# Two-pair staging of the query/key split parts between the Scalar and Vector engines and the DMA to DRAM

A Trainium2 kernel in raw Bass, reviewed for correctness before it was run.

## The reference

~~~python
import numpy as np
import jax
import jax.numpy as jnp
def _softmax(x, axis=-1):
    return jax.nn.softmax(x, axis=axis)
def _gelu(x):
    return jax.nn.gelu(x, approximate=True)
def _silu(x):
    return jax.nn.silu(x)
def _sigmoid(x):
    return jax.nn.sigmoid(x)
def _layernorm(x, axis=-1, eps=1e-05):
    m = jnp.mean(x, axis=axis, keepdims=True)
    v = jnp.var(x, axis=axis, keepdims=True)
    return (x - m) / jnp.sqrt(v + eps)
def _scatter_add(tgt, idx, src, axis=0):
    return tgt.at[idx].add(src)
def _segment_sum(src, seg, n):
    return jax.ops.segment_sum(src, seg, n)
kernel_name = 'mk_seq_preln_d1_jaxref_r4_e858f2'
def setup_inputs(seed: int=0):
    np.random.seed(seed)
    _w = jnp.asarray
    def _L0_attn_setup():
        import jax, jax.numpy as jnp
        import numpy as np
        B, S, DIN, DOUT, H, KVH = (2, 512, 256, 256, 16, 16)
        HD = DOUT // H
        CB = 16
        CS = 16
        SB = 8
        TOPK = 2
        WIN = 64
        SCALE = 1.0 / np.sqrt(HD)
        def _rope(x, hd):
            b, s, d = x.shape
            xh = x.reshape(b, s, d // hd, hd)
            half = hd // 2
            inv = 1.0 / 10000.0 ** (jnp.arange(half, dtype=jnp.float32) * 2.0 / hd)
            ang = jnp.arange(s, dtype=jnp.float32)[:, None] * inv[None, :]
            cos = jnp.cos(ang)[None, :, None, :]
            sin = jnp.sin(ang)[None, :, None, :]
            x1, x2 = (xh[..., 0::2], xh[..., 1::2])
            out = jnp.stack([x1 * cos - x2 * sin, x1 * sin + x2 * cos], axis=-1)
            return out.reshape(b, s, d)
        def _masked_softmax(scores, mask):
            s = jnp.where(mask, scores, -jnp.inf)
            m = jnp.max(s, axis=-1, keepdims=True)
            m = jnp.where(jnp.isfinite(m), m, jnp.zeros_like(m))
            e = jnp.exp(s - m)
            den = jnp.sum(e, axis=-1, keepdims=True)
            return jnp.where(den > 0, e / jnp.where(den > 0, den, 1.0), jnp.zeros_like(e))
        key = jax.random.key(seed)
        ks = jax.random.split(key, 12)
        sc_in = 1.0 / np.sqrt(DIN)
        sc_out = 1.0 / np.sqrt(DOUT)
        return {'x': jax.random.normal(ks[0], (B, S, DIN), jnp.float32), 'Wq': jax.random.normal(ks[1], (DIN, DOUT), jnp.float32) * sc_in, 'Wk': jax.random.normal(ks[2], (DIN, KVH * HD), jnp.float32) * sc_in, 'Wv': jax.random.normal(ks[3], (DIN, KVH * HD), jnp.float32) * sc_in, 'Wo': jax.random.normal(ks[4], (DOUT, DOUT), jnp.float32) * sc_out, 'bo': jnp.zeros((DOUT,), jnp.float32), 'wk_comp': jax.random.normal(ks[5], (CB,), jnp.float32), 'wv_comp': jax.random.normal(ks[6], (CB,), jnp.float32), 'pe': jax.random.normal(ks[7], (CB, KVH * HD), jnp.float32), 'Wg': jax.random.normal(ks[8], (DIN, 3), jnp.float32) * sc_in, 'bg': jnp.zeros((3,), jnp.float32)}
    _L0_attn_in = _L0_attn_setup()
    def _L0_ffn_setup():
        import jax, jax.numpy as jnp
        import numpy as np
        B, S, K, N = (8, 2048, 256, 256)
        key = jax.random.key(seed)
        k1, k2, k3, k4 = jax.random.split(key, 4)
        x = jax.random.normal(k1, (B, S, K), dtype=jnp.float32)
        CB = jnp.clip(jnp.round(jax.random.normal(k2, (N, K), dtype=jnp.float32) * 42.0), -127.0, 127.0)
        SCB = jax.random.uniform(k3, (N,), dtype=jnp.float32, minval=0.5, maxval=2.0)
        bias = jax.random.normal(k4, (N,), dtype=jnp.float32) * 0.02
        return {'x': x, 'CB': CB, 'SCB': SCB, 'bias': bias}
    _L0_ffn_in = _L0_ffn_setup()
    _d = {'L0_attn_x': _L0_attn_in['x'], 'L0_attn_Wq': _L0_attn_in['Wq'], 'L0_attn_Wk': _L0_attn_in['Wk'], 'L0_attn_Wv': _L0_attn_in['Wv'], 'L0_attn_Wo': _L0_attn_in['Wo'], 'L0_attn_bo': _L0_attn_in['bo'], 'L0_attn_wk_comp': _L0_attn_in['wk_comp'], 'L0_attn_wv_comp': _L0_attn_in['wv_comp'], 'L0_attn_pe': _L0_attn_in['pe'], 'L0_attn_Wg': _L0_attn_in['Wg'], 'L0_attn_bg': _L0_attn_in['bg'], 'L0_ffn_CB': _L0_ffn_in['CB'], 'L0_ffn_SCB': _L0_ffn_in['SCB'], 'L0_ffn_bias': _L0_ffn_in['bias']}
    _x0 = _d['L0_attn_x']
    _d['L0_attn_x'] = jax.random.normal(jax.random.fold_in(jax.random.key(seed), 1), (8, 1024, 256), dtype=_x0.dtype)
    del _x0
    return _d
def reference(L0_attn_x, L0_attn_Wq, L0_attn_Wk, L0_attn_Wv, L0_attn_Wo, L0_attn_bo, L0_attn_wk_comp, L0_attn_wv_comp, L0_attn_pe, L0_attn_Wg, L0_attn_bg, L0_ffn_CB, L0_ffn_SCB, L0_ffn_bias):
    def _L0_attn_ref(x, Wq, Wk, Wv, Wo, bo, wk_comp, wv_comp, pe, Wg, bg):
        import jax, jax.numpy as jnp
        import numpy as np
        B, S, DIN, DOUT, H, KVH = (2, 512, 256, 256, 16, 16)
        HD = DOUT // H
        CB = 16
        CS = 16
        SB = 8
        TOPK = 2
        WIN = 64
        SCALE = 1.0 / np.sqrt(HD)
        def _rope(x, hd):
            b, s, d = x.shape
            xh = x.reshape(b, s, d // hd, hd)
            half = hd // 2
            inv = 1.0 / 10000.0 ** (jnp.arange(half, dtype=jnp.float32) * 2.0 / hd)
            ang = jnp.arange(s, dtype=jnp.float32)[:, None] * inv[None, :]
            cos = jnp.cos(ang)[None, :, None, :]
            sin = jnp.sin(ang)[None, :, None, :]
            x1, x2 = (xh[..., 0::2], xh[..., 1::2])
            out = jnp.stack([x1 * cos - x2 * sin, x1 * sin + x2 * cos], axis=-1)
            return out.reshape(b, s, d)
        def _masked_softmax(scores, mask):
            s = jnp.where(mask, scores, -jnp.inf)
            m = jnp.max(s, axis=-1, keepdims=True)
            m = jnp.where(jnp.isfinite(m), m, jnp.zeros_like(m))
            e = jnp.exp(s - m)
            den = jnp.sum(e, axis=-1, keepdims=True)
            return jnp.where(den > 0, e / jnp.where(den > 0, den, 1.0), jnp.zeros_like(e))
        b, s, _ = x.shape
        q = _rope(x @ Wq, HD)
        k = _rope(x @ Wk, HD)
        v = x @ Wv
        nb = (s - CB) // CS + 1
        kb = k[:, :nb * CS].reshape(b, nb, CB, -1) + pe[None, None]
        vb = v[:, :nb * CS].reshape(b, nb, CB, -1) + pe[None, None]
        ck = jnp.einsum('bnkd,k->bnd', kb, wk_comp)
        cv = jnp.einsum('bnkd,k->bnd', vb, wv_comp)
        q4 = q.reshape(b, s, H, HD).transpose(0, 2, 1, 3)
        k4 = k.reshape(b, s, KVH, HD).transpose(0, 2, 1, 3)
        v4 = v.reshape(b, s, KVH, HD).transpose(0, 2, 1, 3)
        ck4 = ck.reshape(b, nb, KVH, HD).transpose(0, 2, 1, 3)
        cv4 = cv.reshape(b, nb, KVH, HD).transpose(0, 2, 1, 3)
        sc = jnp.einsum('bhsd,bhnd->bhsn', q4, ck4) * SCALE
        comp_mask = (jnp.arange(nb) + 1) * CS <= jnp.arange(s)[:, None]
        a_comp = _masked_softmax(sc, comp_mask[None, None])
        out_comp = jnp.einsum('bhsn,bhnd->bhsd', a_comp, cv4).transpose(0, 2, 1, 3).reshape(b, s, DOUT)
        imp = sc.mean(axis=(1, 2))
        _, top_idx = jax.lax.top_k(imp, TOPK)
        pos = (top_idx * CS)[:, :, None] + jnp.arange(SB)[None, None, :]
        pos = pos.reshape(b, TOPK * SB)
        valid = pos < s
        posc = jnp.minimum(pos, s - 1)
        sel_k = jnp.take_along_axis(k, posc[..., None], axis=1) * valid[..., None]
        sel_v = jnp.take_along_axis(v, posc[..., None], axis=1) * valid[..., None]
        M = TOPK * SB
        ks4 = sel_k.reshape(b, M, KVH, HD).transpose(0, 2, 1, 3)
        vs4 = sel_v.reshape(b, M, KVH, HD).transpose(0, 2, 1, 3)
        ss = jnp.einsum('bhsd,bhmd->bhsm', q4, ks4) * SCALE
        causal_sel = jnp.arange(s)[None, :, None] >= pos[:, None, :]
        a_sel = _masked_softmax(ss, (causal_sel & valid[:, None, :])[:, None])
        out_sel = jnp.einsum('bhsm,bhmd->bhsd', a_sel, vs4).transpose(0, 2, 1, 3).reshape(b, s, DOUT)
        sw = jnp.einsum('bhsd,bhtd->bhst', q4, k4) * SCALE
        rows = jnp.arange(s)[:, None]
        cols = jnp.arange(s)[None, :]
        wmask = (cols <= rows) & (cols > rows - WIN)
        a_win = _masked_softmax(sw, wmask[None, None])
        out_win = jnp.einsum('bhst,bhtd->bhsd', a_win, v4).transpose(0, 2, 1, 3).reshape(b, s, DOUT)
        g = jax.nn.softmax(x @ Wg + bg, axis=-1)
        out = g[..., 0:1] * out_comp + g[..., 1:2] * out_sel + g[..., 2:3] * out_win
        return out @ Wo + bo
    def _L0_ffn_ref(x, CB, SCB, bias):
        import jax, jax.numpy as jnp
        import numpy as np
        B, S, K, N = (8, 2048, 256, 256)
        out = jnp.einsum('bsk,nk->bsn', x, CB)
        out = out * (SCB * (1.0 / 127.0)) + bias
        return out
    x = L0_attn_x
    x = x + _L0_attn_ref(_layernorm(x, axis=-1), L0_attn_Wq, L0_attn_Wk, L0_attn_Wv, L0_attn_Wo, L0_attn_bo, L0_attn_wk_comp, L0_attn_wv_comp, L0_attn_pe, L0_attn_Wg, L0_attn_bg)
    x = x + _L0_ffn_ref(_layernorm(x, axis=-1), L0_ffn_CB, L0_ffn_SCB, L0_ffn_bias)
    return x
_drawn_inputs = setup_inputs
def setup_inputs(seed=0):
    import zlib
    import numpy as np
    out = dict(_drawn_inputs(seed))
    spreads = {'L0_attn_bo': (0.0, 0.1), 'L0_attn_bg': (0.0, 0.597)}
    factors = {'L0_ffn_bias': 22.42}
    for name, (base, spread) in spreads.items():
        noise = np.random.default_rng([zlib.crc32(name.encode()), seed]).standard_normal(out[name].shape)
        drawn = base * np.exp(spread * noise) if base else spread * noise
        out[name] = jnp.asarray(drawn.astype(out[name].dtype))
    for name, factor in factors.items():
        out[name] = (out[name] * factor).astype(out[name].dtype)
    return out
~~~

## The kernel before

This version passed the check below.

Parts that the change does not touch are left out, as marked.

~~~python
import numpy as np
import concourse.bass as bass
from concourse import mybir
from contextlib import ExitStack
F32 = mybir.dt.float32
BF16 = mybir.dt.bfloat16
F16 = mybir.dt.float16
U32 = mybir.dt.uint32
ALU = mybir.AluOpType
ACT = mybir.ActivationFunctionType
AX = mybir.AxisListType
ds = bass.ds
P = 128
B, S, D = 8, 1024, 256
H, HD = 16, 16
T = S // P
PAIRS = T // 2
DC = D // P
NB = S // 16
NSEL = 16
WIN = 64
NCS = NB + NSEL
KW = P + WIN
U = 4
NU = H // U
VC = HD + 1
V_COLS = (slice(0, VC), slice(VC, VC + HD), slice(VC + HD, VC + 2 * HD))
VPC = VC + 2 * HD
EARLY, LATE = slice(0, H - U), slice(H - U, H)
OC = 3 * VC
NP1 = 3 * D + 3
Q_PARTS = (0, 0, 0, 1, 1, 2)
K_PARTS = (0, 1, 2, 0, 1, 0)
NSLOT = len(Q_PARTS)
KR_ROWS = NSLOT * HD
MASKED = -1e30
LEAST = 1e29
EPS = 1e-5
P_BIAS = 11 * float(np.log(2.0))
def shape_constants():
    p = np.arange(P)
    t = np.arange(T)
    def bits(a):
        return (np.ascontiguousarray(a, np.float32).view(np.uint32) >> 16).astype(np.uint16)
    j = np.arange(KW) - WIN
    ok = (j[None, :] <= p[:, None]) & (j[None, :] > p[:, None] - WIN)
# ... lines 47 to 53 left out
    pick_w = np.zeros((P, H, KW))
    for part in range(3):
        for h in range(H):
            pick_w[part * H + h, h, :] = 1.0
    for k in range(WIN):
        pick_w[WIN + k, :, P + k] = 1.0
# ... lines 60 to 63 left out
    pick_cs = np.zeros((P, H, NCS))
    for part in range(3):
        for h in range(H):
            pick_cs[part * H + h, h, :NB] = 1.0
            pick_cs[48 + part * H + h, h, NB:] = 1.0
    cs_mask_cols = np.zeros((P, S))
    cs_mask_cols[:NB] = np.where((n[:, None] + 1) * 16 <= q[None, :], 0.0, MASKED)
# ... lines 71 to 73 left out
    }
    half = HD // 2
    inv = (1.0 / 10000.0 ** (np.arange(half, dtype=np.float32) * np.float32(2.0) / np.float32(HD))).astype(np.float32)
    ang = np.arange(S, dtype=np.float32)[:, None] * inv[None, :]
    cos = np.repeat(np.cos(ang), 2, axis=1)
# ... lines 79 to 93 left out
    }
    return (
        {k: np.ascontiguousarray(bits(v).reshape(P, -1)) for k, v in b16.items()},
        {k: np.ascontiguousarray(v.astype(np.float32).reshape(v.shape[0], -1)) for k, v in f32.items()},
    )
def build(nc, x, Wq, Wk, Wv, Wo, bo, wk_comp, wv_comp, pe_, Wg, bg, CB, SCB, bias, consts, out):
    ctx = ExitStack()
    with ctx:
        def sb(name, shape, dt=F32):
            return ctx.enter_context(nc.sbuf_tensor(name, shape, dt))
        def sem(name):
            return ctx.enter_context(nc.semaphore(name))
# ... lines 106 to 131 left out
        bg_all = sb("bg_all", [P, 3])
        wk_col = sb("wk_col", [P, 1])
        wv_col = sb("wv_col", [P, 1])
        wk_all = sb("wk_all", [P, NB // 4])
        pe_key = sb("pe_key", [P, 2])
        weighted_k = sb("weighted_k", [P, D])
        gather = sb("gather", [P, T, NCS])
        minus_half = sb("minus_half", [P, 1])
        p_bias = sb("p_bias", [P, 1])
        x_in = sb("x_in", [P, T, D])
        bn6 = sb("bn6", [P, 2, 2, 6])
        mean_var = sb("mean_var", [P, 2, 2, 2])
        var_eps = sb("var_eps", [P, 2, 2])
        rstd = sb("rstd", [P, 2, 2])
        xn = sb("xn", [P, 2, D])
        xnT = sb("xnT", [P, 2, DC, P])
        qk = sb("qk", [P, 2, 2 * D])
        rope_s = sb("rope_s", [P, 2, 2 * D])
        roped = sb("roped", [P, 2, 2 * D])
        rest = sb("rest", [P, 2, 4, P])
        shared = sb("shared", [P, 6144])
        parts = shared[:, 0:3 * 4 * P].bitcast(BF16).rearrange("p (a c s) -> p a c s", a=3, c=4)
        taken = [0]
        def part_of_shared(rows, *shape):
            n = int(np.prod(shape))
            a = shared[0:rows, taken[0]:taken[0] + n]
            taken[0] += n
            names = "abc"[:len(shape)]
            return a.rearrange(f"p ({' '.join(names)}) -> p {' '.join(names)}", **dict(zip(names, shape)))
        k_tok = sb("k_tok", [P, T, D])
        attn = k_tok
        q_sums = sb("q_sums", [P, T, 2])
        values = sb("values", [P, T, D])
        v_rest = sb("v_rest", [P, T, D])
        v_parts = sb("v_parts", [P, T, H, VPC], BF16)
        gate = sb("gate", [P, T, 3])
        q_stack = sb("q_stack", [KR_ROWS, H, S], BF16)
        k_stack = sb("k_stack", [KR_ROWS, H, WIN + S], BF16)
        cs_stack = sb("cs_stack", [KR_ROWS, H, NCS], BF16)
        ck = sb("ck", [P, 2, NCS])
        ck_rest = sb("ck_rest", [P, 2, NCS])
        ck_parts = sb("ck_parts", [P, 3, 2, NCS], BF16)
        q_sum = sb("q_sum", [P, 2])
# ... lines 175 to 188 left out
        neg_parts = sb("neg_parts", [P, 3, 3, H], BF16)
        block_of = shared[:, 6144 - T * NCS:].rearrange("p (t n) -> p t n", t=T)
        p_own = part_of_shared(P, 2, U * P)
        p_cs = part_of_shared(NCS, 2, U * P)
# ... lines 193 to 197 left out
        before_parts = rope_s[:, 0, 0:U * WIN].bitcast(F16).rearrange("p (s k) -> p s k", s=2)
        rest_b = rest[:].rearrange("p u c q -> p (u c q)").bitcast(BF16)
        v_tile = rest_b[:, 0:H * VPC].rearrange("p (h v) -> p h v", h=H)
        v_prev = rest_b[:, H * VPC:2 * H * VPC].rearrange("p (h v) -> p h v", h=H)
# ... lines 202 to 214 left out
        ps = ctx.enter_context(nc.psum_tensor("ps", [P, 8, 512], F32))
        part_dram = nc.dram_tensor("part_dram", [3, 2, H, HD, S], BF16).ap()
        cs_dram = nc.dram_tensor("cs_dram", [3, H, HD, NCS], BF16).ap()
# ... lines 218 to 238 left out
        s_qkt = sem("qk_transposed")
        s_hi = sem("high_part")
        s_rest = sem("rest_after_high")
        s_rest1 = sem("qk_transposes_read")
        s_mid = sem("mid_part")
        s_lo = sem("low_part")
        s_part_out = sem("parts_in_dram")
        s_stack = sem("stacks_in")
        s_vhi = sem("values_high")
# ... lines 248 to 317 left out
        def shaped(dst, src):
            if len(dst.shape) == 3:
                src = src.rearrange("p (a b) -> p a b", a=dst.shape[1])
            elif len(dst.shape) == 4:
                src = src.rearrange("p (a b c) -> p a b c", a=dst.shape[1], b=dst.shape[2])
            return src
        loads = [(dst, shaped(dst, src)) for dst, src in loads]
        for k, w in enumerate((Wq, Wk, Wv)):
            loads.append((w_in[:, :, k * D:(k + 1) * D], w.rearrange("(c p) n -> p c n", p=P)))
        loads.append((w_in[:, :, 3 * D:], Wg.rearrange("(c p) n -> p c n", p=P)))
        loads.append((w_out[:], Wo.rearrange("(c p) n -> p c n", p=P)))
        loads.append((x1[:], CB.rearrange("(c p) k -> p c k", p=P)))
        loads.append((pe_sb, pe_))
        for dst, v in ((bo_all, bo), (bias_all, bias), (scb_all, SCB), (bg_all, bg)):
            loads.append((dst[:], v.partition_broadcast(P)))
        loads.append((wk_all[:], wk_comp.partition_broadcast(P)))
        for dst, v in ((wk_col, wk_comp), (wv_col, wv_comp)):
            for g in range(8):
                loads.append((dst[16 * g:16 * g + 16, :], v.rearrange("(p a) -> p a", a=1)))
        def done(eng, s, n):
            eng.wait_ge(s, n + 1)
        def settled(eng):
            eng.sem_inc(s_settled, 1)
        class Tile:
            def __init__(self, t, slot, pair, alone, first_two):
                self.t, self.u, self.i = t, slot, pair
                self.alone = alone
                self.first_two = first_two
                self.last = isinstance(t, int) and t == T - 1
        def qk_bank(k):
            return 0 if k.last else 3
        def known(t):
            return Tile(t, t % 2, t // 2, t == 0, t < 2)
        def over_tiles(eng, step):
            step(known(0), known(1), None, None)
            step(known(1), known(2), known(0), None)
            step(known(2), known(3), known(1), known(0))
            with eng.Fori(1, PAIRS - 1) as i:
                c, d, e, f, g = (Tile(i * 2 + k, k % 2, i + k // 2, False, False) for k in range(-1, 4))
                step(e, f, d, c)
                step(f, g, e, d)
            step(known(T - 1), None, known(T - 2), known(T - 3))
        def x_tiles(b):
            return x[ds(b, 1)].rearrange("a (t p) d -> p (a t) d", p=P)
        cs_places = ((slice(0, NB), 0), (slice(NB, NCS), VC))
        block = ctx.enter_context(nc.Block())
        @block.sync
        def _(sp):
            for dst, src in loads:
                sp.dma_start(dst, src).then_inc(s_const, 16)
            sp.dma_start(x_in[:], x_tiles(0)).then_inc(s_x, 16)
            def next_residual(b, i):
                for u in range(2):
                    done(sp, s_x1, b * T + i * 2 + u)
                    settled(sp)
                    sp.wait_ge(s_xr[u], (b * (PAIRS + 1) + i + 1) * 16)
                    settled(sp)
                    t = ((i + 1) % PAIRS) * 2 + u
                    sp.dma_start(x_res[:, u], x[ds(b, 1), t * P:(t + 1) * P].rearrange("a p d -> p (a d)")).then_inc(s_xr[u], 16)
            def store(b, i):
                for u in range(2):
                    t = i * 2 + u
                    done(sp, s_y, b * T + t)
                    settled(sp)
                    sp.dma_start(out[ds(b, 1), t * P:(t + 1) * P].rearrange("a p d -> p (a d)"), y[:, u]).then_inc(s_out[u], 16)
            def parts_out(b, i):
                done(sp, s_lo, b * T + i * 2 + 1)
                settled(sp)
                for part in range(3):
                    sp.dma_start(
                        part_dram[part, :, :, :, i * 2 * P:(i + 1) * 2 * P].rearrange("w (g h) d s -> (h d) (w g) s", g=2),
                        parts[:, part],
                    ).then_inc(s_part_out, 16)
            def stacks_in(b, half):
                sp.wait_ge(s_part_out, (b * PAIRS + half * 2 + 2) * 48)
                settled(sp)
                cols = slice(half * 4 * P, (half + 1) * 4 * P)
                for slot in range(NSLOT):
                    rows = slice(slot * HD, slot * HD + HD)
                    sp.dma_start(q_stack[rows, :, cols], part_dram[Q_PARTS[slot], 0, :, :, cols].rearrange("h d s -> d h s")).then_inc(s_stack, 16)
                    sp.dma_start(k_stack[rows, :, half * 4 * P + WIN:(half + 1) * 4 * P + WIN],
                                 part_dram[K_PARTS[slot], 1, :, :, cols].rearrange("h d s -> d h s")).then_inc(s_stack, 16)
            def side_pass(ob, pb):
                for i in range(PAIRS):
                    if ob is not None:
                        next_residual(ob, i)
                    if pb is not None and i == 2:
                        stacks_in(pb, 0)
                    if ob is not None:
                        store(ob, i)
                    if pb is not None:
                        parts_out(pb, i)
                if pb is not None:
                    stacks_in(pb, 1)
            def side_attention(b, last):
                done(sp, s_ckp, b)
# ... lines 414 to 420 left out
                for hs, loaded in ((EARLY, s_vt[0]), (LATE, s_vt[1])):
                    sp.dma_start(v_tile[:, hs], v_parts[:, 0, hs]).then_inc(loaded, 16)
                    for rows in (slice(0, WIN), slice(WIN, P)):
                        sp.dma_start(v_prev[rows, hs], v_parts[WIN:P, T - 1, hs]).then_inc(loaded, 16)
                if not last:
                    done(sp, s_xused, b)
                    settled(sp)
                    sp.wait_ge(s_x, (b + 1) * 16)
                    settled(sp)
                    sp.dma_start(x_in[:], x_tiles(b + 1)).then_inc(s_x, 16)
                for u in range(2):
                    sp.dma_start(x_res[:, u], x[ds(b, 1), u * P:(u + 1) * P].rearrange("a p d -> p (a d)")).then_inc(s_xr[u], 16)
                with sp.Fori(1, T) as t:
                    for hs, loaded, left in ((EARLY, s_vt[0], 1), (LATE, s_vt[1], 0)):
                        sp.wait_ge(s_pv, (b * T + t) * NU - left)
                        settled(sp)
                        sp.wait_ge(loaded, (b * T + t) * 48)
                        settled(sp)
                        sp.dma_start(v_tile[:, hs], v_parts[:, ds(t, 1), hs].rearrange("p a h d -> p (a h) d")).then_inc(loaded, 16)
                        for rows in (slice(0, WIN), slice(WIN, P)):
                            sp.dma_start(v_prev[rows, hs], v_parts[WIN:P, ds(t - 1, 1), hs].rearrange("p a h d -> p (a h) d")).then_inc(loaded, 16)
            side_pass(None, 0)
            with sp.Fori(0, B - 1) as b:
                side_attention(b, False)
                side_pass(b, b + 1)
                for u in range(2):
                    sp.wait_ge(s_xr[u], (b + 1) * (PAIRS + 1) * 16)
                settled(sp)
            side_attention(B - 1, True)
            side_pass(B - 1, None)
            sp.wait_ge(s_x, B * 16)
            for u in range(2):
                sp.wait_ge(s_out[u], B * PAIRS * 16)
                sp.wait_ge(s_xr[u], B * (PAIRS + 1) * 16)
        @block.tensor
        def _(pe):
            pe.wait_ge(s_const, 16 * len(loads))
            for kc in range(DC):
                for ncn in range(DC):
                    last = pe.transpose(ps[:, kc, ncn * P:(ncn + 1) * P], x1[:, ncn, kc * P:(kc + 1) * P], ident_f[:])
            last.then_inc(s_setup_pe, 1)
            pe.wait_ge(s_w, 2)
            for g in range(2):
# ... lines 464 to 486 left out
            def turn_qk(b, k):
# ... lines 488 to 491 left out
                for c in range(4):
                    last = pe.transpose(ps[:, qk_bank(k), c * P:(c + 1) * P], roped[:, k.u, c * P:(c + 1) * P], ident_f[:])
                last.then_inc(s_qkt, 1)
            def turn_attn(b, k):
# ... lines 496 to 592 left out
            def row_scores(b, t, c):
# ... lines 594 to 606 left out
                pe.matmul(ps[:, 2, 0:U * NCS].rearrange("p (h k) -> p h k", h=U), ident_b[:],
                          cs_mask[:, ds(t, 1), :].broadcast_to([P, U, NCS]), start=False, stop=True, skip_group_check=True).then_inc(s_a, 1)
            def maxima(b, t):
                done(pe, s_neg, (b * T + t) * 5 + 4)
# ... lines 611 to 615 left out
            def column_scores(b, t, c, first):
# ... lines 617 to 632 left out
                pe.matmul(ps[0:NCS, 4, :].rearrange("p (h k) -> p h k", h=U), ident_b[:, 0:NCS],
                          cs_mask_cols[:, ds(t * P, P)].unsqueeze(1).broadcast_to([P, U, P]), start=False, stop=True, skip_group_check=True).then_inc(s_b, 1)
                if not first:
                    pe.wait_ge(s_exp, k * 3)
# ... lines 637 to 708 left out
        def _(act):
            def copy(o, i):
                return act.activation(o, i, ACT.Copy)
            def chunks(a):
                return a.rearrange("p (c q) -> p c q", c=DC)
            def copy_attention(b, k):
                copy(attn_t, attn[:, ds(k.t, 1), :].rearrange("p a d -> p (a d)")).then_inc(s_at, 1)
            def projections_and_output(ob, pb):
                def step(k, after, before, older):
                    if pb is not None:
                        n = pb * T + k.t
                        done(act, s_xt_ps, n)
                        copy(xnT[:, k.u], chunks(ps[:, 0, 0:D])).then_inc(s_xt, 1)
                    if ob is not None:
                        n = ob * T + k.t
                        done(act, s_at_ps, n)
                        if not k.alone:
                            act.wait_ge(s_wo, n)
                        copy(attnT, chunks(ps[:, 4, 0:D])).then_inc(s_atT, 1)
                    if pb is not None:
                        if older:
                            middle(pb, older)
                        n = pb * T + k.t
                        done(act, s_proj, n)
                        if not k.first_two:
                            act.wait_ge(s_rc, n - 1)
                            act.wait_ge(s_rs, n - 1)
                        copy(qk[:, k.u], ps[:, 1, :]).then_inc(s_qk, 1)
                        copy(values[:, ds(k.t, 1), :].rearrange("p a d -> p (a d)"), ps[:, 2, 0:D])
                        copy(gate[:, ds(k.t, 1), :].rearrange("p a c -> p (a c)"), ps[:, 2, D:D + 3]).then_inc(s_vg, 1)
                    if ob is not None:
                        if before:
                            turn_copied(ob, before)
                        if after:
                            copy_attention(ob, after)
                    if pb is not None and before:
                        high(ob, pb, before)
                def turn_copied(b, k):
                    n = b * T + k.t
                    done(act, s_x2t_ps, n)
                    if not k.alone:
                        act.wait_ge(s_ffn, n)
                    copy(x2nT, chunks(ps[:, 6, 0:D])).then_inc(s_x2t, 1)
                def high(ob, pb, k):
                    n = pb * T + k.t
                    done(act, s_rope, n)
                    if ob is not None:
                        done(act, s_at, ob * T + k.t)
                    copy(k_tok[:, ds(k.t, 1), :].rearrange("p a d -> p (a d)"), roped[:, k.u, D:2 * D]).then_inc(s_ktok, 1)
                    done(act, s_qkt, n)
                    if not k.first_two:
                        act.wait_ge(s_part_out, (pb * PAIRS + k.i) * 48)
                    here = slice(k.u * P, k.u * P + P)
                    copy(parts[:, 0, :, here], ps[:, qk_bank(k), :].rearrange("p (c q) -> p c q", c=4)).then_inc(s_hi, 1)
                def middle(pb, k):
                    done(act, s_rest, pb * T + k.t)
                    copy(parts[:, 1, :, k.u * P:k.u * P + P], rest[:, k.u]).then_inc(s_mid, 1)
                if ob is not None:
                    done(act, s_attn, (ob * T + T - 1) * 2 + 1)
                    copy_attention(ob, known(0))
                over_tiles(act, step)
                if ob is not None:
                    turn_copied(ob, known(T - 1))
                if pb is not None:
                    high(ob, pb, known(T - 1))
                    middle(pb, known(T - 2))
                    middle(pb, known(T - 1))
            def probabilities(b, t, c, first):
                k = (b * T + t) * NU + c
                if not first:
                    act.wait_ge(s_pv, k - 1)
                s = c % 2
                for j, (full, halves, scores) in enumerate((
                    (p_own[:, s, :], own_parts[:, s, 0, :], ps[:, 3, :]),
                    (p_cs[:, s, :], csp_parts[:, s, 0, :], ps[0:NCS, 4, :]),
                    (p_before[:, s, :], before_parts[0:WIN, s, :], ps[0:WIN, 5, 0:U * WIN]),
                )):
                    done(act, s_b, k * 3 + j)
                    bias = p_bias[0:full.shape[0], :]
                    act.activation(full, scores, ACT.Exp, bias=bias)
                    act.activation(halves, scores, ACT.Exp, bias=bias).then_inc(s_exp, 1)
            def selection_and_attention(b):
                done(act, s_vg, b * T + T - 1)
                by_head = lambda a: a.rearrange("p t (h d) -> p t h d", h=H)
                copy(v_parts[:, :, :, 0:HD], by_head(values[:])).then_inc(s_vhi, 1)
                done(act, s_vrest, b)
                copy(v_parts[:, :, :, V_COLS[1]], by_head(v_rest[:])).then_inc(s_vmid, 1)
                done(act, s_gsub, b * 3 + 2)
                act.activation(gate[:], gate[:], ACT.Exp).then_inc(s_gexp, 1)
                done(act, s_sel_ps, b)
                for rows, at in cs_places:
                    copy(cs_parts[rows, :, 0, at:at + HD], ps[rows, 5, 0:D].rearrange("p (h d) -> p h d", h=H)).then_inc(s_cvhi, 1)
                for k, (rows, at) in enumerate(cs_places):
                    done(act, s_cvrest, b * 2 + k)
                    copy(cs_parts[rows, :, 1, at:at + HD], cs_rest[rows]).then_inc(s_cvmid, 1)
                for c in range(NU):
                    probabilities(b, 0, c, c < 2)
                with act.Fori(1, T) as t:
                    for c in range(NU):
                        probabilities(b, t, c, False)
            projections_and_output(None, 0)
            with act.Fori(0, B - 1) as b:
                selection_and_attention(b)
                projections_and_output(b, b + 1)
# ... lines 813 to 815 left out
        def _(dve):
# ... lines 817 to 844 left out
            def x_tile(k):
                return x_in[:, ds(k.t, 1), :].rearrange("p a d -> p (a d)")
            def normalise_x(b, k):
                n = b * T + k.t
                done(dve, s_rstd, n)
                if not k.first_two:
                    dve.wait_ge(s_xt_ps, n - 1)
                dve.tensor_scalar(xn[:, k.u], x_tile(k), mean_var[:, 0, k.u, 0:1], rstd[:, 0, k.u:k.u + 1],
                                  ALU.subtract, ALU.mult).then_inc(s_xn, 1)
            def by_16(a):
                return a.rearrange("p (h d) -> p h d", d=HD)
            def rope_cos(b, k):
                n = b * T + k.t
                done(dve, s_qk, n)
                if not k.first_two:
                    dve.wait_ge(s_qkt, n - 1)
                    dve.wait_ge(s_ktok, n - 1)
                dve.tensor_tensor(by_16(roped[:, k.u]), by_16(qk[:, k.u]), cos[:, ds(k.t, 1), :].broadcast_to([P, 2 * H, HD]), ALU.mult).then_inc(s_rc, 1)
            def rope_add(b, k):
                n = b * T + k.t
                done(dve, s_rc, n)
                done(dve, s_rs, n)
                dve.tensor_tensor(roped[:, k.u], roped[:, k.u], rope_s[:, k.u], ALU.add).then_inc(s_rope, 1)
            def split(b, k):
                n = b * T + k.t
                done(dve, s_hi, n)
                here = slice(k.u * P, k.u * P + P)
                if not k.first_two:
                    done(dve, s_lo, n - 2)
                if not k.alone:
                    done(dve, s_ckt, n - 1)
                    settled(dve)
                dve.tensor_tensor(rest[:, k.u], ps[:, qk_bank(k), :].rearrange("p (c q) -> p c q", c=4), parts[:, 0, :, here], ALU.subtract).then_inc(s_rest, 1)
                dve.tensor_tensor(by_16(weighted_k[:]), by_16(ps[:, qk_bank(k), D:2 * D]), wk_all[:].unsqueeze(1).broadcast_to([P, 16, 16]), ALU.mult).then_inc(s_wk, 1)
                dve.tensor_reduce(q_sums[:, ds(k.t, 1), :].rearrange("p a g -> p (a g)"), ps[:, qk_bank(k), 0:D].rearrange("p (g s) -> p g s", g=2), AX.X, ALU.add).then_inc(s_rest1, 1)
                done(dve, s_wk, n)
                dve.tensor_reduce(ck[:, :, ds(k.t * 8, 8)], weighted_k[:].rearrange("p (g n k) -> p g n k", g=2, k=16), AX.X, ALU.add).then_inc(s_ckt, 1)
            def low(b, k):
                n = b * T + k.t
                here = slice(k.u * P, k.u * P + P)
                done(dve, s_mid, n)
                settled(dve)
                dve.tensor_tensor(parts[:, 2, :, here], rest[:, k.u], parts[:, 1, :, here], ALU.subtract).then_inc(s_lo, 1)
            def selection(b):
                done(dve, s_ckt, b * T + T - 1)
                done(dve, s_rest1, b * T + T - 1)
                dve.tensor_tensor(ck[:, :, 0:NB], ck[:, :, 0:NB], pe_key[:].unsqueeze(2).broadcast_to([P, 2, NB]), ALU.add).then_inc(s_ck, 1)
                dve.tensor_reduce(q_sum[:], q_sums[:].rearrange("p t g -> p g t"), AX.X, ALU.add).then_inc(s_qsum, 1)
                low(b, known(T - 2))
                low(b, known(T - 1))
                done(dve, s_imp_ps, b)
                dve.tensor_copy(imp[:], ps[0:1, 1, 0:NB]).then_inc(s_top, 1)
                done(dve, s_top, b * 4)
                settled(dve)
                dve.max(imp_max[:], imp[:]).then_inc(s_top, 1)
                done(dve, s_top, b * 4 + 1)
                settled(dve)
                dve.max_index(imp_idx[:], imp_max[:], imp[:]).then_inc(s_top, 1)
                done(dve, s_top, b * 4 + 2)
                dve.tensor_scalar(sel_start[:], imp_idx[:], 16.0, None, ALU.mult).then_inc(s_top, 1)
                done(dve, s_start_ps, b)
                dve.tensor_copy(start_all[:], ps[:, 2, 0:3]).then_inc(s_start, 1)
                done(dve, s_start, b)
                for j in range(2):
                    cols = slice(NB + 8 * j, NB + 8 * j + 8)
                    dve.tensor_scalar(gather[:, :, cols], since[:], start_all[:, j:j + 1], None, ALU.is_equal).then_inc(s_onehot, 1)
                for j in range(2):
                    cols = slice(NB + 8 * j, NB + 8 * j + 8)
                    dve.tensor_scalar(cs_mask[:, :, cols], since[:], start_all[:, j:j + 1], MASKED, ALU.is_lt, ALU.mult).then_inc(s_smask, 1)
                dve.tensor_scalar(cs_mask_cols[NB:NCS, :], since_cols, start_all[NB:NCS, 2:3], MASKED, ALU.is_lt, ALU.mult).then_inc(s_smask, 1)
                by_head = lambda a: a.rearrange("p t (h d) -> p t h d", h=H)
                done(dve, s_vhi, b)
                dve.tensor_tensor(by_head(v_rest[:]), by_head(values[:]), v_parts[:, :, :, 0:HD], ALU.subtract).then_inc(s_vrest, 1)
                dve.tensor_tensor(gate[:], gate[:], bg_all[:].unsqueeze(1).broadcast_to([P, T, 3]), ALU.add).then_inc(s_gsub, 1)
                done(dve, s_gsub, b * 3)
                dve.tensor_reduce(gate_max[:], gate[:], AX.X, ALU.max).then_inc(s_gsub, 1)
                done(dve, s_gsub, b * 3 + 1)
                dve.tensor_tensor(gate[:], gate[:], gate_max[:].unsqueeze(2).broadcast_to([P, T, 3]), ALU.subtract).then_inc(s_gsub, 1)
                done(dve, s_selk_ps, b)
                dve.tensor_copy(ck[:, :, NB:NCS], ps[:, 4, 0:2 * NSEL].rearrange("p (g n) -> p g n", g=2)).then_inc(s_cks, 1)
                done(dve, s_cks, b * 4)
                dve.tensor_copy(ck_parts[:, 0], ck[:]).then_inc(s_cks, 1)
                done(dve, s_cks, b * 4 + 1)
                dve.tensor_tensor(ck_rest[:], ck[:], ck_parts[:, 0], ALU.subtract).then_inc(s_cks, 1)
                done(dve, s_cks, b * 4 + 2)
                dve.tensor_copy(ck_parts[:, 1], ck_rest[:]).then_inc(s_cks, 1)
                done(dve, s_cks, b * 4 + 3)
                dve.tensor_tensor(ck_parts[:, 2], ck_rest[:], ck_parts[:, 1], ALU.subtract).then_inc(s_ckp, 1)
                done(dve, s_vmid, b)
                dve.tensor_tensor(v_parts[:, :, :, V_COLS[2]], by_head(v_rest[:]), v_parts[:, :, :, V_COLS[1]], ALU.subtract).then_inc(s_vlo, 1)
                reduce_first_windows(b)
            def selected_values(b):
                done(dve, s_sel_ps, b)
                for k, (rows, at) in enumerate(cs_places):
                    done(dve, s_cvhi, b * 2 + k)
                    dve.tensor_tensor(cs_rest[rows], ps[rows, 5, 0:D].rearrange("p (h d) -> p h d", h=H), cs_parts[rows, :, 0, at:at + HD],
                                      ALU.subtract).then_inc(s_cvrest, 1)
                done(dve, s_gexp, b)
                dve.tensor_reduce(gate_sum[:], gate[:], AX.X, ALU.add).then_inc(s_gate, 1)
# ... lines 944 to 949 left out
                for k, (rows, at) in enumerate(cs_places):
                    done(dve, s_cvmid, b * 2 + k)
                    dve.tensor_tensor(cs_parts[rows, :, 2, at:at + HD], cs_rest[rows], cs_parts[rows, :, 1, at:at + HD], ALU.subtract).then_inc(s_cvlo, 1)
                done(dve, s_gate, b * 4 + 3)
            def reduce_unit(b, t, c):
                done(dve, s_a, (b * T + t) * NU + c)
                hs = slice(c * U, c * U + U)
                dve.tensor_reduce(neg_max[:, 0, hs].rearrange("p (j h) -> p j h", j=2),
                                  ps[:, 0:2, 0:2 * KW].rearrange("p j (h k) -> p j h k", h=2), AX.X, ALU.max, negate=True)
# ... lines 959 to 973 left out
            def split_maxima(b, t):
# ... lines 975 to 979 left out
                done(dve, s_neg, n * 5 + 1)
                dve.tensor_tensor(neg_rest[:], neg_lim[:], neg_parts[:, :, 0], ALU.subtract).then_inc(s_neg, 1)
                done(dve, s_neg, n * 5 + 2)
                dve.tensor_copy(neg_parts[:, :, 1], neg_rest[:]).then_inc(s_neg, 1)
                done(dve, s_neg, n * 5 + 3)
                dve.tensor_tensor(neg_parts[:, :, 2], neg_rest[:], neg_parts[:, :, 1], ALU.subtract).then_inc(s_neg, 1)
            def copy_maxima(b, t):
                done(dve, s_mt_ps, b * T + t)
                dve.tensor_copy(rows_w[0:48, ds(t * P, P)], ps[0:48, 2, 0:64].bitcast(BF16)).then_inc(s_mt, 1)
                dve.tensor_copy(rows_cs[0:96, ds(t * P, P)], ps[0:96, 2, 64:128].bitcast(BF16)).then_inc(s_mt, 1)
                done(dve, s_mt, (b * T + t) * 2 + 1)
                settled(dve)
            def low_parts(b, t, c):
                k = (b * T + t) * NU + c
                s = c % 2
                done(dve, s_exp, k * 3)
                dve.tensor_tensor(own_parts[:, s, 1, :], p_own[:, s, :], own_parts[:, s, 0, :], ALU.subtract).then_inc(s_low, 1)
                done(dve, s_exp, k * 3 + 2)
                dve.tensor_tensor(before_parts[WIN:P, s, :], p_before[:, s, :], before_parts[0:WIN, s, :], ALU.subtract).then_inc(s_low, 1)
            def combine(b, t, j):
                m = (b * T + t) * 2 + j
# ... lines 1001 to 1006 left out
                done(dve, s_den, m * 3 + 1)
                dve.tensor_tensor(weight[:, hs], den_inv[:, hs], branch_gate[:, ds(t, 1), :].broadcast_to([P, 8, 3]), ALU.mult).then_inc(s_den, 1)
                done(dve, s_den, m * 3 + 2)
                dve.tensor_tensor(weighted[:], o[:, :, :, 0:HD], weight[:, hs].unsqueeze(3).broadcast_to([P, 8, 3, HD]),
# ... lines 1011 to 1038 left out
            def normalise_x1(b, k):
                n = b * T + k.t
                done(dve, s_rstd2, n)
                if not k.alone:
                    dve.wait_ge(s_x2t_ps, n)
                dve.tensor_scalar(x2n, x1[:, k.u], mean_var[:, 1, k.u, 0:1], rstd[:, 1, k.u:k.u + 1], ALU.subtract, ALU.mult).then_inc(s_x2n, 1)
            def result(b, k):
                n = b * T + k.t
# ... lines 1047 to 1052 left out
                if not k.first_two:
                    dve.wait_ge(s_out[k.u], (b * PAIRS + k.i) * 16)
                dve.tensor_tensor(y[:, k.u], ffn, x1b[:, k.u], ALU.add).then_inc(s_y, 1)
            def projections_and_output(ob, pb):
# ... lines 1057 to 1113 left out
        def _(pool):
# ... lines 1115 to 1127 left out
            def projections_and_output(ob, pb):
                def step(k, after, before, older):
                    if pb is not None and after:
                        deviation(pb * T + after.t, 0, after.u, s_ve, s_rstd)
                    if ob is not None:
                        pool.wait_ge(s_xr[k.u], (ob * (PAIRS + 1) + k.i + 1) * 16)
                        pool.tensor_tensor(x_res[:, k.u], x_res[:, k.u], bo_all[:], ALU.add).then_inc(s_xrb, 1)
                    if pb is not None:
# ... lines 1136 to 1145 left out
            def attention(b):
                with pool.Fori(0, T) as t:
                    for c in range(NU):
                        k = (b * T + t) * NU + c
                        done(pool, s_exp, k * 3 + 1)
                        pool.tensor_tensor(csp_parts[:, c % 2, 1, :], p_cs[:, c % 2, :], csp_parts[:, c % 2, 0, :], ALU.subtract).then_inc(s_low_cs, 1)
            pool.wait_ge(s_const, 16 * len(loads))
            pool.wait_ge(s_w, 1)
# ... lines 1154 to 1159 left out
INS = ["L0_attn_x", "L0_attn_Wq", "L0_attn_Wk", "L0_attn_Wv", "L0_attn_Wo", "L0_attn_bo", "L0_attn_wk_comp",
       "L0_attn_wv_comp", "L0_attn_pe", "L0_attn_Wg", "L0_attn_bg", "L0_ffn_CB", "L0_ffn_SCB", "L0_ffn_bias"]
def kernel(**inputs):
# ... lines 1163 to 1168 left out
    for name in INS:
        a = _np.ascontiguousarray(inputs[name])
        arrays[f"in_{name}"] = a
        args.append(nc.dram_tensor(f"in_{name}", a.shape, _mybir.dt.from_np(a.dtype), kind="ExternalInput").ap())
    consts = {}
    for group in shape_constants():
        for name, a in group.items():
            arrays[f"const_{name}"] = a
            consts[name] = nc.dram_tensor(f"const_{name}", a.shape, _mybir.dt.from_np(a.dtype), kind="ExternalInput").ap()
    out = nc.dram_tensor("out", (B, S, D), _mybir.dt.float32, kind="ExternalOutput").ap()
# ... lines 1179 to 1182 left out
~~~

## The change

The three bfloat16 parts of the rotated queries and keys are staged in `parts` and sent to `part_dram` one pair of tiles at a time. The change gives `parts` room for two pairs, indexed by `k.i % 2`, so that the Scalar engine can fill one half while the DMAs of the previous pair drain the other. The wait in `high` is therefore relaxed from the previous pair to the pair before it. One initial increment of `s_part_out` keeps every wait value positive, and the waits on it gain a matching `+ 1`.

~~~diff
--- before.py
+++ after.py
@@ -149,9 +149,9 @@
         rope_s = sb("rope_s", [P, 2, 2 * D])
         roped = sb("roped", [P, 2, 2 * D])
         rest = sb("rest", [P, 2, 4, P])
         shared = sb("shared", [P, 6144])
-        parts = shared[:, 0:3 * 4 * P].bitcast(BF16).rearrange("p (a c s) -> p a c s", a=3, c=4)
+        parts = shared[:, 0:3 * 4 * 2 * P].bitcast(BF16).rearrange("p (a c s) -> p a c s", a=3, c=4)
         taken = [0]
         def part_of_shared(rows, *shape):
             n = int(np.prod(shape))
             a = shared[0:rows, taken[0]:taken[0] + n]
@@ -345,8 +345,10 @@
                 self.first_two = first_two
                 self.last = isinstance(t, int) and t == T - 1
         def qk_bank(k):
             return 0 if k.last else 3
+        def here(k):
+            return ds((k.i % 2) * 2 * P + k.u * P, P)
         def known(t):
             return Tile(t, t % 2, t // 2, t == 0, t < 2)
         def over_tiles(eng, step):
             step(known(0), known(1), None, None)
@@ -385,12 +387,12 @@
                 settled(sp)
                 for part in range(3):
                     sp.dma_start(
                         part_dram[part, :, :, :, i * 2 * P:(i + 1) * 2 * P].rearrange("w (g h) d s -> (h d) (w g) s", g=2),
-                        parts[:, part],
+                        parts[:, part, :, (i % 2) * 2 * P:(i % 2 + 1) * 2 * P],
                     ).then_inc(s_part_out, 16)
             def stacks_in(b, half):
-                sp.wait_ge(s_part_out, (b * PAIRS + half * 2 + 2) * 48)
+                sp.wait_ge(s_part_out, (b * PAIRS + half * 2 + 2) * 48 + 1)
                 settled(sp)
                 cols = slice(half * 4 * P, (half + 1) * 4 * P)
                 for slot in range(NSLOT):
                     rows = slice(slot * HD, slot * HD + HD)
@@ -438,8 +440,9 @@
                         settled(sp)
                         sp.dma_start(v_tile[:, hs], v_parts[:, ds(t, 1), hs].rearrange("p a h d -> p (a h) d")).then_inc(loaded, 16)
                         for rows in (slice(0, WIN), slice(WIN, P)):
                             sp.dma_start(v_prev[rows, hs], v_parts[WIN:P, ds(t - 1, 1), hs].rearrange("p a h d -> p (a h) d")).then_inc(loaded, 16)
+            sp.sem_inc(s_part_out, 1)
             side_pass(None, 0)
             with sp.Fori(0, B - 1) as b:
                 side_attention(b, False)
                 side_pass(b, b + 1)
@@ -756,14 +759,13 @@
                         done(act, s_at, ob * T + k.t)
                     copy(k_tok[:, ds(k.t, 1), :].rearrange("p a d -> p (a d)"), roped[:, k.u, D:2 * D]).then_inc(s_ktok, 1)
                     done(act, s_qkt, n)
                     if not k.first_two:
-                        act.wait_ge(s_part_out, (pb * PAIRS + k.i) * 48)
-                    here = slice(k.u * P, k.u * P + P)
-                    copy(parts[:, 0, :, here], ps[:, qk_bank(k), :].rearrange("p (c q) -> p c q", c=4)).then_inc(s_hi, 1)
+                        act.wait_ge(s_part_out, (pb * PAIRS + k.i - 1) * 48 + 1)
+                    copy(parts[:, 0, :, here(k)], ps[:, qk_bank(k), :].rearrange("p (c q) -> p c q", c=4)).then_inc(s_hi, 1)
                 def middle(pb, k):
                     done(act, s_rest, pb * T + k.t)
-                    copy(parts[:, 1, :, k.u * P:k.u * P + P], rest[:, k.u]).then_inc(s_mid, 1)
+                    copy(parts[:, 1, :, here(k)], rest[:, k.u]).then_inc(s_mid, 1)
                 if ob is not None:
                     done(act, s_attn, (ob * T + T - 1) * 2 + 1)
                     copy_attention(ob, known(0))
                 over_tiles(act, step)
@@ -867,25 +869,23 @@
                 dve.tensor_tensor(roped[:, k.u], roped[:, k.u], rope_s[:, k.u], ALU.add).then_inc(s_rope, 1)
             def split(b, k):
                 n = b * T + k.t
                 done(dve, s_hi, n)
-                here = slice(k.u * P, k.u * P + P)
                 if not k.first_two:
                     done(dve, s_lo, n - 2)
                 if not k.alone:
                     done(dve, s_ckt, n - 1)
                     settled(dve)
-                dve.tensor_tensor(rest[:, k.u], ps[:, qk_bank(k), :].rearrange("p (c q) -> p c q", c=4), parts[:, 0, :, here], ALU.subtract).then_inc(s_rest, 1)
+                dve.tensor_tensor(rest[:, k.u], ps[:, qk_bank(k), :].rearrange("p (c q) -> p c q", c=4), parts[:, 0, :, here(k)], ALU.subtract).then_inc(s_rest, 1)
                 dve.tensor_tensor(by_16(weighted_k[:]), by_16(ps[:, qk_bank(k), D:2 * D]), wk_all[:].unsqueeze(1).broadcast_to([P, 16, 16]), ALU.mult).then_inc(s_wk, 1)
                 dve.tensor_reduce(q_sums[:, ds(k.t, 1), :].rearrange("p a g -> p (a g)"), ps[:, qk_bank(k), 0:D].rearrange("p (g s) -> p g s", g=2), AX.X, ALU.add).then_inc(s_rest1, 1)
                 done(dve, s_wk, n)
                 dve.tensor_reduce(ck[:, :, ds(k.t * 8, 8)], weighted_k[:].rearrange("p (g n k) -> p g n k", g=2, k=16), AX.X, ALU.add).then_inc(s_ckt, 1)
             def low(b, k):
                 n = b * T + k.t
-                here = slice(k.u * P, k.u * P + P)
                 done(dve, s_mid, n)
                 settled(dve)
-                dve.tensor_tensor(parts[:, 2, :, here], rest[:, k.u], parts[:, 1, :, here], ALU.subtract).then_inc(s_lo, 1)
+                dve.tensor_tensor(parts[:, 2, :, here(k)], rest[:, k.u], parts[:, 1, :, here(k)], ALU.subtract).then_inc(s_lo, 1)
             def selection(b):
                 done(dve, s_ckt, b * T + T - 1)
                 done(dve, s_rest1, b * T + T - 1)
                 dve.tensor_tensor(ck[:, :, 0:NB], ck[:, :, 0:NB], pe_key[:].unsqueeze(2).broadcast_to([P, 2, NB]), ALU.add).then_inc(s_ck, 1)
~~~

## The check

The check is the build for the chip, then a run in the instruction-level simulator with its race detector on. The run must end, and the outputs must be finite and agree with the reference within bounds. The ways it can end:

A. it passes
B. a data race: two accesses to the same memory (SBUF, PSUM or DRAM) that nothing orders, a PSUM bank conflict among them
C. a semaphore race: a wait that different increments can meet, or an increment or clear that is not ordered with a wait and can change what the wait sees
D. deadlock or hang: instructions wait on each other for ever, whether the build finds the cycle, the simulator stops, or the run times out
E. NaN or inf turns up in an output or on the way
F. wrong values: finite, but they differ from the reference by more than the check allows
G. a read of memory that was never written or still holds another tile's data, or an access out of bounds
H. the build refuses the kernel: no space, an operand or instruction that the hardware rules do not allow, or a check of the builder such as low-precision accumulation
I. the chip stops the program with an error

## The review, before the run

**Semaphore `s_part_out` (highest risk).** SP adds 1 once, then each `parts_out` adds 3 × 16. There are two kinds of waiter.
- ACT in `high` waits for `(pb * PAIRS + k.i - 1) * 48 + 1`.
- SP in `stacks_in` waits for `(b * PAIRS + half * 2 + 2) * 48 + 1`.

The totals are right. Pair `k.i` needs pairs up to `k.i - 2` drained, which is `k.i - 1` pairs of this batch. For `pb = 0`, `k.i = 1` the value is 1, met by `sp.sem_inc(s_part_out, 1)`. No wait exceeds what is eventually posted.

The open question is which increments can meet each wait. Before the change, pair i was written only after every earlier pair's DMAs had finished, so one pair was in flight. Now two can be.

The first pass shows it, with `ob` None and `pb = 0`:
- ACT in step 5 runs `middle(3)`, then `high(4)`. There `k.i = 2`, so it waits for 49, meant as pair 0's three DMAs plus the initial 1.
- `middle(3)` posts `s_mid`, which lets DVE run `low(3)`, and that posts `s_lo`.
- DVE must issue `low(3)` before `split(4)`. In the old code `high(2)` waited for pair 0's DMAs, which needed `low(1)`. The opposite order would have deadlocked, and the diff leaves the DVE order alone.
- SP's `parts_out(0, 1)` needs only `done(sp, s_lo, 3)`. Nothing between `parts_out(0)` and `parts_out(1)` waits on `s_part_out`; `stacks_in(pb, 0)` comes at `i == 2`.

So pair 1's DMAs can issue while ACT still waits for 49 and pair 0 is draining. Two completions of pair 0 plus one of pair 1 also give 1 + 48 = 49. ACT would then overwrite half 0 of `parts` while one DMA still reads it.

The Trainium skill's DMA page says two DMAs in flight must not share one semaphore in this way, and that sharing a queue does not order their completions. Elsewhere the kernel avoids the pattern with `s_out[u]`, `s_xr[u]`, and `sp.wait_ge(loaded, (b * T + t) * 48)` before reissuing. Two semaphores chosen by pair parity, or an SP wait before `parts_out(1)`, would close it.

**Other waits on the same semaphore.**
- `high(2)` and `high(3)` wait for the previous batch's total, which SP already saw complete in `stacks_in(pb, 1)`. Safe.
- `high(6)` and `high(7)` wait for pairs 0 and 1. SP waited for both at `i == 2` before issuing pair 2. Safe.
- `stacks_in` waits for everything issued so far in both halves. Safe.

**Data in `parts`.** If the counts mean what they should, half 0 is rewritten only after pair 0 is drained. `middle` and `low` follow `high` through ACT program order and `s_mid`. Across batches, the stack loads and attention order reuse.

**Shape.** 3 × 4 × 256 float32 words hold 3 × 4 × 512 bf16 values. The DMA source slice remains [128, 4, 256], matching its destination. The largest start in `here` is 256 + 128 = 384, which ends at 512.

**Overlap in `shared`.** `parts` grows from 1536 to 3072 words of 6144. `block_of` begins at 5504 and is clear. `p_cs` ends at 2048. It and the other attention buffers are read before `s_attn`, on which ACT waits before the next projection pass. Some views are in omitted lines, so a buffer live during projection or selection cannot be excluded between 1536 and 3072.

**Builder.** `k.i % 2` becomes a modulo of a loop register inside `Fori`. The visible code has no other register modulo, so a refusal is possible but unlikely.

**Rest.** `rest` reuse is still guarded by `done(dve, s_lo, n - 2)`. PSUM banks and arithmetic are unchanged. The relaxed wait adds no cycle.

**Least trusted place:** ACT's wait in `high` for tiles 4 and 5 against pair 1's increments.

A 19%, B 9%, C 62%, D 1%, E 1%, F 2%, G 1%, H 5%, I 0%.

Forecast: C.

## The result

The version failed with a semaphore race.

~~~text
SemaphoreRace: SP (I-104) increments semaphore 127:parts_in_dram from 49 to 65 and is not ordered after Activation (I-8353)'s wait for it >= 49, which can be met by SP (I-99) (incremented it to 17), SP (I-100) (incremented it to 33), SP (I-101) (incremented it to 49) and also by SP (I-100) (incremented it to 33), SP (I-101) (incremented it to 49) and this update: on hardware the wait may pass after either.
~~~

## The repair

A later version passed the same check. Against the failing version:

~~~diff
--- before.py
+++ after.py
@@ -377,18 +377,21 @@
                     t = ((i + 1) % PAIRS) * 2 + u
                     sp.dma_start(x_res[:, u], x[ds(b, 1), t * P:(t + 1) * P].rearrange("a p d -> p (a d)")).then_inc(s_xr[u], 16)
             def store(b, i):
                 for u in range(2):
                     t = i * 2 + u
                     done(sp, s_y, b * T + t)
                     settled(sp)
                     sp.dma_start(out[ds(b, 1), t * P:(t + 1) * P].rearrange("a p d -> p (a d)"), y[:, u]).then_inc(s_out[u], 16)
             def parts_out(b, i):
+                if i % 2:
+                    sp.wait_ge(s_part_out, (b * PAIRS + i) * 48 + 1)
+                    settled(sp)
                 done(sp, s_lo, b * T + i * 2 + 1)
                 settled(sp)
                 for part in range(3):
                     sp.dma_start(
                         part_dram[part, :, :, :, i * 2 * P:(i + 1) * 2 * P].rearrange("w (g h) d s -> (h d) (w g) s", g=2),
                         parts[:, part, :, (i % 2) * 2 * P:(i % 2 + 1) * 2 * P],
                     ).then_inc(s_part_out, 16)
             def stacks_in(b, half):
                 sp.wait_ge(s_part_out, (b * PAIRS + half * 2 + 2) * 48 + 1)
~~~

## Why

**The fault.** In `high`, the Scalar engine waits for `(pb * PAIRS + k.i - 1) * 48 + 1` on `s_part_out`. For `pb = 0` and `k.i = 2` that is 49: the 1 from `sp.sem_inc(s_part_out, 1)` plus the three DMAs of pair 0. But `parts_out(b, 1)` adds to the same semaphore after nothing more than `done(sp, s_lo, b * T + i * 2 + 1)`. It does not wait for pair 0's DMAs to finish.

**Reading the message.** `side_pass(None, 0)` is plain Python, and with `ob` None it issues `parts_out(0, 0)` and then `parts_out(0, 1)`.
- The steps to 17, 33 and 49 (I-99, I-100, I-101) are the first three increments after the initial 1, so they are pair 0's parts 0, 1 and 2.
- The step from 49 to 65 (I-104) is the fourth, part 0 of pair 1. The two instruction numbers between fit the wait and `settled(sp)`.
- Only `pb = 0`, `k.i = 2` gives a wait of 49, so the Activation wait belongs to tile 4 or 5. The message does not say which.

**Why I-104 can precede that wait.** The second trip of the Scalar engine's `Fori` (i = 2) opens with the step whose `older` is tile 3 and `before` is tile 4. `middle(3)` runs first and posts `s_mid`. `low(3)` then posts `s_lo`, which releases pair 1's DMAs, and none of this needs the wait in `high(4)` to pass. The vector engine's order is in lines left out. The old code shows it all the same: `high(4)` waited for 96 there, which includes pair 1's DMAs and hence `low(3)`, and that version passed.

So 1 + 16 + 16 + 16 = 49 can also come from I-100, I-101 and I-104, with I-99 unfinished. I-99 reads `parts[:, 0]` in half 0, which is what the copy in `high(4)` overwrites.

The old wait kept one pair in flight. `high(2)` waited for pair 0's 48, and pair 1's DMAs came after it through `s_hi`, `s_mid` and `s_lo`. Relaxing it removed the only thing that ordered pair 1's increments after pair 0's completion.

**The repair.** For odd i, SP now waits for `(b * PAIRS + i) * 48 + 1` before issuing the pair. At b = 0, i = 1 this is 49, and pair 1 has not been issued, so only I-99 to I-101 can supply it. The Activation wait then has one set of increments that can meet it, and passing it means pair 0 has left half 0.

This cures the fault rather than hiding it. The second half of `parts` keeps its use, since the Scalar engine may still fill one half while the other drains.

Even pairs need no new wait. Pair 2 follows `stacks_in(pb, 0)`, which waits for pairs 0 and 1. Pair 0 of a later batch follows `stacks_in(pb, 1)`, which waits for all four.

**Not settled.** The new wait at i = 3 (145 for b = 0) guards no visible wait: `high` with `k.i = 3` waits for 97, and the next waits after it, in `stacks_in(pb, 1)` and in `high` for tiles 2 and 3 of the following batch, want the full 193. A repair for i = 1 alone was not run. Nor was the new wait without `settled(sp)`, which follows the kernel's habit after waits on SP. The `+ 1` offset, the larger `parts` and `here(k)` appear unchanged in the passing version, so they are not the cause.

## On a chip

It could do harm: the Trainium skill's DMA page reports that when two DMAs in flight share a semaphore, the later one's engine completions can fill the earlier one's count, and stale data was seen on trn2. Here `high` could overwrite half 0 of `parts` while pair 0's DMA still reads it, sending wrong query and key parts to `part_dram`. By the code, pair 0 is issued well before pair 1, so how often this would happen is not shown.

## The review in hindsight

The review forecast C and was right. The step that decided it was to ask which increments can meet each wait instead of checking only totals: "Two completions of pair 0 plus one of pair 1 also give 1 + 48 = 49." That is the alternative set the tool printed, and the tiles named, 4 and 5, are the only ones whose wait is 49.

It also showed that nothing in `side_pass` between `parts_out(0)` and `parts_out(1)` waits on the semaphore, and cleared `high(6)` and `high(7)` through the `stacks_in` wait. Its suggested "SP wait before `parts_out(1)`" is what the repair does at i = 1.

One small weakness: for the order of `low(3)` before `split(4)` it argued from `high(2)` and `low(1)`. The direct instance is the old `high(4)`, which waited for 96 and so needed `low(3)`.

## What to carry to other kernels

When a buffer is doubled and a wait is relaxed by one round, recheck what that wait was ordering besides the buffer: here it also kept one round of DMAs in flight on a shared semaphore. For every wait, list all increments that may already be issued when it is tested, and see whether any other subset reaches the value. A correct total is not enough. If two rounds can overlap on one counter, have the issuer wait for the earlier round before starting the next, or give each in-flight slot its own semaphore, as the Trainium skill's DMA page advises.
